# RMSNorm mean-square computation for the first block's two norms: accumulated squares written straight into var_eps, with renumbered statistics semaphores

A Trainium2 kernel in raw Bass, reviewed for correctness before it was run.

## The reference

~~~python
import numpy as np
import jax
import jax.numpy as jnp
def _softmax(x, axis=-1):
    return jax.nn.softmax(x, axis=axis)
def _gelu(x):
    return jax.nn.gelu(x, approximate=True)
def _silu(x):
    return jax.nn.silu(x)
def _sigmoid(x):
    return jax.nn.sigmoid(x)
def _layernorm(x, axis=-1, eps=1e-05):
    m = jnp.mean(x, axis=axis, keepdims=True)
    v = jnp.var(x, axis=axis, keepdims=True)
    return (x - m) / jnp.sqrt(v + eps)
def _scatter_add(tgt, idx, src, axis=0):
    return tgt.at[idx].add(src)
def _segment_sum(src, seg, n):
    return jax.ops.segment_sum(src, seg, n)
kernel_name = 'mk_cond_seq_d2_seqx_r8_a44a9b'
def setup_inputs(seed: int=0):
    np.random.seed(seed)
    _w = jnp.asarray
    def _rec_inputs():
        import jax
        import jax.numpy as jnp
        _rk = jax.random.key(seed)
        x = 7.22e-05 + 1 * jax.random.normal(jax.random.fold_in(_rk, 1), (16, 128, 128), jnp.float32)
        _lenS = 128 - jax.random.randint(jax.random.fold_in(_rk, 7), (16,), 0, max(1, 128 // 4) + 1, jnp.int32)
        _lenS2 = 128 - jax.random.randint(jax.random.fold_in(_rk, 8), (16,), 0, max(1, 128 // 4) + 1, jnp.int32)
        cond_1024 = 0.0061147 + 1.02565 * jax.random.normal(jax.random.fold_in(_rk, 11), (16, 128), jnp.float32)
        _validS = jnp.arange(128)[None, :] < _lenS[:, None]
        _validS2 = jnp.arange(128)[None, :] < _lenS2[:, None]
        _causal = jnp.tril(jnp.ones((128, 128), dtype=bool))
        mask_BxS_bk1 = jnp.broadcast_to(_validS[:, :], (16, 128))
        return (x, cond_1024, mask_BxS_bk1)
    x, cond_1024, mask_BxS_bk1 = _rec_inputs()
    def _L0_cond_setup():
        import jax, jax.numpy as jnp
        import numpy as np
        DIM = 128
        MLP_RATIO = 4
        EPS = 1e-06
        def rmsnorm(x, w):
            return x * jax.lax.rsqrt(jnp.mean(x * x, axis=-1, keepdims=True) + EPS) * w
        def film(x, cond, w, b):
            ss = cond @ w + b
            scale, shift = jnp.split(ss, 2, axis=-1)
            return x * (1.0 + scale[:, None, :]) + shift[:, None, :]
        key = jax.random.key(seed)
        ks = jax.random.split(key, 16)
        B, N, D = (4, 256, DIM)
        H = D * MLP_RATIO
        s = lambda fan_in: 1.0 / np.sqrt(fan_in)
        return {'x': jax.random.normal(ks[0], (B, N, D), jnp.float32), 'cond': jax.random.normal(ks[1], (B, D), jnp.float32), 'norm1_w': jnp.ones((D,), jnp.float32), 'film1_w': jax.random.normal(ks[2], (D, 2 * D), jnp.float32) * s(D), 'film1_b': jnp.zeros((2 * D,), jnp.float32), 'q_w': jax.random.normal(ks[3], (D, D), jnp.float32) * s(D), 'q_b': jnp.zeros((D,), jnp.float32), 'k_w': jax.random.normal(ks[4], (D, D), jnp.float32) * s(D), 'k_b': jnp.zeros((D,), jnp.float32), 'v_w': jax.random.normal(ks[5], (D, D), jnp.float32) * s(D), 'v_b': jnp.zeros((D,), jnp.float32), 'proj_w': jax.random.normal(ks[6], (D, D), jnp.float32) * s(D), 'proj_b': jnp.zeros((D,), jnp.float32), 'norm2_w': jnp.ones((D,), jnp.float32), 'film2_w': jax.random.normal(ks[7], (D, 2 * D), jnp.float32) * s(D), 'film2_b': jnp.zeros((2 * D,), jnp.float32), 'mlp_w1': jax.random.normal(ks[8], (D, H), jnp.float32) * s(D), 'mlp_b1': jnp.zeros((H,), jnp.float32), 'mlp_w2': jax.random.normal(ks[9], (H, D), jnp.float32) * s(H), 'mlp_b2': jnp.zeros((D,), jnp.float32)}
    _L0_cond_all = _L0_cond_setup()
    _L0_cond_in = {k: v for k, v in _L0_cond_all.items() if k in ('norm1_w', 'film1_w', 'film1_b', 'q_w', 'q_b', 'k_w', 'k_b', 'v_w', 'v_b', 'proj_w', 'proj_b', 'norm2_w', 'film2_w', 'film2_b', 'mlp_w1', 'mlp_b1', 'mlp_w2', 'mlp_b2')}
    del _L0_cond_all
    def _L1_cond_setup():
        import jax, jax.numpy as jnp
        import numpy as np
        B, N, C = (8, 128, 128)
        H = 16
        HD = C // H
        MLP = 4 * C
        EPS = 1e-06
        def _layernorm(x):
            mu = jnp.mean(x, axis=-1, keepdims=True)
            var = jnp.mean((x - mu) ** 2, axis=-1, keepdims=True)
            return (x - mu) * jax.lax.rsqrt(var + EPS)
        def _modulate(x, shift, scale):
            return x * (1.0 + scale[:, None, :]) + shift[:, None, :]
        def _attention(x, padding_mask, qkv_w, qkv_b, proj_w, proj_b):
            b, n, cdim = x.shape
            qkv = x @ qkv_w.T + qkv_b
            qkv = qkv.reshape(b, n, 3, H, HD).transpose(2, 0, 3, 1, 4)
            q, k, v = (qkv[0], qkv[1], qkv[2])
            scale = HD ** (-0.5)
            attn = jnp.einsum('bhnd,bhmd->bhnm', q, k) * scale
            mask = padding_mask[:, None, :] & padding_mask[:, :, None]
            attn = jnp.where(mask[:, None, :, :], attn, -1000000000.0)
            attn = jax.nn.softmax(attn, axis=-1)
            out = jnp.einsum('bhnm,bhmd->bhnd', attn, v)
            out = out.transpose(0, 2, 1, 3).reshape(b, n, cdim)
            return out @ proj_w.T + proj_b
        key = jax.random.key(seed)
        ks = jax.random.split(key, 12)
        x = jax.random.normal(ks[0], (B, N, C), dtype=jnp.float32)
        c = jax.random.normal(ks[1], (B, C), dtype=jnp.float32)
        lengths = jax.random.randint(ks[2], (B,), N // 2, N + 1)
        padding_mask = jnp.arange(N)[None, :] < lengths[:, None]
        s = 0.02
        qkv_w = jax.random.normal(ks[3], (3 * C, C), dtype=jnp.float32) * s
        qkv_b = jnp.zeros((3 * C,), dtype=jnp.float32)
        proj_w = jax.random.normal(ks[4], (C, C), dtype=jnp.float32) * s
        proj_b = jnp.zeros((C,), dtype=jnp.float32)
        fc1_w = jax.random.normal(ks[5], (MLP, C), dtype=jnp.float32) * s
        fc1_b = jnp.zeros((MLP,), dtype=jnp.float32)
        fc2_w = jax.random.normal(ks[6], (C, MLP), dtype=jnp.float32) * s
        fc2_b = jnp.zeros((C,), dtype=jnp.float32)
        ada_w = jax.random.normal(ks[7], (6 * C, C), dtype=jnp.float32) * s
        ada_b = jnp.zeros((6 * C,), dtype=jnp.float32)
        return {'x': x, 'c': c, 'padding_mask': padding_mask, 'qkv_w': qkv_w, 'qkv_b': qkv_b, 'proj_w': proj_w, 'proj_b': proj_b, 'fc1_w': fc1_w, 'fc1_b': fc1_b, 'fc2_w': fc2_w, 'fc2_b': fc2_b, 'ada_w': ada_w, 'ada_b': ada_b}
    _L1_cond_all = _L1_cond_setup()
    _L1_cond_in = {k: v for k, v in _L1_cond_all.items() if k in ('qkv_w', 'qkv_b', 'proj_w', 'proj_b', 'fc1_w', 'fc1_b', 'fc2_w', 'fc2_b', 'ada_w', 'ada_b')}
    del _L1_cond_all
    return {'x': x, 'cond_1024': cond_1024, 'mask_BxS_bk1': mask_BxS_bk1, 'L0_cond_norm1_w': _L0_cond_in['norm1_w'], 'L0_cond_film1_w': _L0_cond_in['film1_w'], 'L0_cond_film1_b': _L0_cond_in['film1_b'], 'L0_cond_q_w': _L0_cond_in['q_w'], 'L0_cond_q_b': _L0_cond_in['q_b'], 'L0_cond_k_w': _L0_cond_in['k_w'], 'L0_cond_k_b': _L0_cond_in['k_b'], 'L0_cond_v_w': _L0_cond_in['v_w'], 'L0_cond_v_b': _L0_cond_in['v_b'], 'L0_cond_proj_w': _L0_cond_in['proj_w'], 'L0_cond_proj_b': _L0_cond_in['proj_b'], 'L0_cond_norm2_w': _L0_cond_in['norm2_w'], 'L0_cond_film2_w': _L0_cond_in['film2_w'], 'L0_cond_film2_b': _L0_cond_in['film2_b'], 'L0_cond_mlp_w1': _L0_cond_in['mlp_w1'], 'L0_cond_mlp_b1': _L0_cond_in['mlp_b1'], 'L0_cond_mlp_w2': _L0_cond_in['mlp_w2'], 'L0_cond_mlp_b2': _L0_cond_in['mlp_b2'], 'L1_cond_qkv_w': _L1_cond_in['qkv_w'], 'L1_cond_qkv_b': _L1_cond_in['qkv_b'], 'L1_cond_proj_w': _L1_cond_in['proj_w'], 'L1_cond_proj_b': _L1_cond_in['proj_b'], 'L1_cond_fc1_w': _L1_cond_in['fc1_w'], 'L1_cond_fc1_b': _L1_cond_in['fc1_b'], 'L1_cond_fc2_w': _L1_cond_in['fc2_w'], 'L1_cond_fc2_b': _L1_cond_in['fc2_b'], 'L1_cond_ada_w': _L1_cond_in['ada_w'], 'L1_cond_ada_b': _L1_cond_in['ada_b']}
def reference(x, cond_1024, mask_BxS_bk1, L0_cond_norm1_w, L0_cond_film1_w, L0_cond_film1_b, L0_cond_q_w, L0_cond_q_b, L0_cond_k_w, L0_cond_k_b, L0_cond_v_w, L0_cond_v_b, L0_cond_proj_w, L0_cond_proj_b, L0_cond_norm2_w, L0_cond_film2_w, L0_cond_film2_b, L0_cond_mlp_w1, L0_cond_mlp_b1, L0_cond_mlp_w2, L0_cond_mlp_b2, L1_cond_qkv_w, L1_cond_qkv_b, L1_cond_proj_w, L1_cond_proj_b, L1_cond_fc1_w, L1_cond_fc1_b, L1_cond_fc2_w, L1_cond_fc2_b, L1_cond_ada_w, L1_cond_ada_b):
    import jax
    import jax.numpy as jnp
    def _L0_cond_ref(x, cond, norm1_w, film1_w, film1_b, q_w, q_b, k_w, k_b, v_w, v_b, proj_w, proj_b, norm2_w, film2_w, film2_b, mlp_w1, mlp_b1, mlp_w2, mlp_b2):
        import jax, jax.numpy as jnp
        import numpy as np
        DIM = 128
        MLP_RATIO = 4
        EPS = 1e-06
        def rmsnorm(x, w):
            return x * jax.lax.rsqrt(jnp.mean(x * x, axis=-1, keepdims=True) + EPS) * w
        def film(x, cond, w, b):
            ss = cond @ w + b
            scale, shift = jnp.split(ss, 2, axis=-1)
            return x * (1.0 + scale[:, None, :]) + shift[:, None, :]
        B, N, D = x.shape
        x_in = x
        h = film(rmsnorm(x, norm1_w), cond, film1_w, film1_b)
        Q = h @ q_w + q_b
        K = h @ k_w + k_b
        V = h @ v_w + v_b
        scores = jnp.einsum('bnd,bmd->bnm', Q, K) * D ** (-0.5)
        attn = jax.nn.softmax(scores, axis=-1)
        out = jnp.einsum('bnm,bmd->bnd', attn, V)
        x = x_in + (out @ proj_w + proj_b)
        x_in = x
        h = film(rmsnorm(x, norm2_w), cond, film2_w, film2_b)
        h = jax.nn.gelu(h @ mlp_w1 + mlp_b1, approximate=False) @ mlp_w2 + mlp_b2
        return x_in + h
    def _L1_cond_ref(x, c, padding_mask, qkv_w, qkv_b, proj_w, proj_b, fc1_w, fc1_b, fc2_w, fc2_b, ada_w, ada_b):
        import jax, jax.numpy as jnp
        import numpy as np
        B, N, C = (8, 128, 128)
        H = 16
        HD = C // H
        MLP = 4 * C
        EPS = 1e-06
        def _layernorm(x):
            mu = jnp.mean(x, axis=-1, keepdims=True)
            var = jnp.mean((x - mu) ** 2, axis=-1, keepdims=True)
            return (x - mu) * jax.lax.rsqrt(var + EPS)
        def _modulate(x, shift, scale):
            return x * (1.0 + scale[:, None, :]) + shift[:, None, :]
        def _attention(x, padding_mask, qkv_w, qkv_b, proj_w, proj_b):
            b, n, cdim = x.shape
            qkv = x @ qkv_w.T + qkv_b
            qkv = qkv.reshape(b, n, 3, H, HD).transpose(2, 0, 3, 1, 4)
            q, k, v = (qkv[0], qkv[1], qkv[2])
            scale = HD ** (-0.5)
            attn = jnp.einsum('bhnd,bhmd->bhnm', q, k) * scale
            mask = padding_mask[:, None, :] & padding_mask[:, :, None]
            attn = jnp.where(mask[:, None, :, :], attn, -1000000000.0)
            attn = jax.nn.softmax(attn, axis=-1)
            out = jnp.einsum('bhnm,bhmd->bhnd', attn, v)
            out = out.transpose(0, 2, 1, 3).reshape(b, n, cdim)
            return out @ proj_w.T + proj_b
        mod = jax.nn.silu(c) @ ada_w.T + ada_b
        shift_msa, scale_msa, gate_msa, shift_mlp, scale_mlp, gate_mlp = jnp.split(mod, 6, axis=1)
        h = _modulate(_layernorm(x), shift_msa, scale_msa)
        x = x + gate_msa[:, None, :] * _attention(h, padding_mask, qkv_w, qkv_b, proj_w, proj_b)
        h = _modulate(_layernorm(x), shift_mlp, scale_mlp)
        h = jax.nn.gelu(h @ fc1_w.T + fc1_b, approximate=True) @ fc2_w.T + fc2_b
        x = x + gate_mlp[:, None, :] * h
        return x
    x = _L0_cond_ref(x, cond_1024, L0_cond_norm1_w, L0_cond_film1_w, L0_cond_film1_b, L0_cond_q_w, L0_cond_q_b, L0_cond_k_w, L0_cond_k_b, L0_cond_v_w, L0_cond_v_b, L0_cond_proj_w, L0_cond_proj_b, L0_cond_norm2_w, L0_cond_film2_w, L0_cond_film2_b, L0_cond_mlp_w1, L0_cond_mlp_b1, L0_cond_mlp_w2, L0_cond_mlp_b2)
    x = _L1_cond_ref(x, cond_1024, mask_BxS_bk1, L1_cond_qkv_w, L1_cond_qkv_b, L1_cond_proj_w, L1_cond_proj_b, L1_cond_fc1_w, L1_cond_fc1_b, L1_cond_fc2_w, L1_cond_fc2_b, L1_cond_ada_w, L1_cond_ada_b)
    return x
_drawn_inputs = setup_inputs
def setup_inputs(seed=0):
    import zlib
    import numpy as np
    out = dict(_drawn_inputs(seed))
    spreads = {'L0_cond_norm1_w': (1.0, 0.2),
     'L0_cond_film1_b': (0.0, 0.1),
     'L0_cond_q_b': (0.0, 0.1),
     'L0_cond_k_b': (0.0, 0.8),
     'L0_cond_v_b': (0.0, 0.1),
     'L0_cond_proj_b': (0.0, 0.1),
     'L0_cond_norm2_w': (1.0, 0.2),
     'L0_cond_film2_b': (0.0, 0.1),
     'L0_cond_mlp_b1': (0.0, 0.1),
     'L0_cond_mlp_b2': (0.0, 0.1),
     'L1_cond_qkv_b': (0.0, 0.8),
     'L1_cond_proj_b': (0.0, 0.8),
     'L1_cond_fc1_b': (0.0, 0.8),
     'L1_cond_fc2_b': (0.0, 0.8),
     'L1_cond_ada_b': (0.0, 0.8)}
    factors = {'L1_cond_qkv_w': 8.0,
     'L1_cond_proj_w': 8.0,
     'L1_cond_fc1_w': 8.0,
     'L1_cond_fc2_w': 8.0,
     'L1_cond_ada_w': 5.363}
    for name, (base, spread) in spreads.items():
        noise = np.random.default_rng([zlib.crc32(name.encode()), seed]).standard_normal(out[name].shape)
        drawn = base * np.exp(spread * noise) if base else spread * noise
        out[name] = jnp.asarray(drawn.astype(out[name].dtype))
    for name, factor in factors.items():
        out[name] = (out[name] * factor).astype(out[name].dtype)
    return out
~~~

## The kernel before

This version passed the check below.

Parts that the change does not touch are left out, as marked.

~~~python
from contextlib import ExitStack
import concourse.bass as bass
from concourse import mybir
F32 = mybir.dt.float32
F32R = mybir.dt.float32r
BF16 = mybir.dt.bfloat16
I32 = mybir.dt.int32
ALU = mybir.AluOpType
ACT = mybir.ActivationFunctionType
AX = mybir.AxisListType
B, N, C = 16, 128, 128
H, HD = 16, 8
F = 4 * C
FC = F // C
G = 4
EPS = 1e-6
MASKED = -1e9
MASK_ROW, MAX_ROW = 1, 2
TILE, STEP = 32, 4
LEAD = 7
S_BANK = (0, 1, 0, 4)
T_BANK = (2, 5, 2, 3)
UP_BANK = (5, 2, 3, 0, 1) + (4, 2, 3, 0, 1) * 3
DOWN_BANK = (5, 7)
_W = [("cond", B), ("film1", 2 * C), ("cols0", 16), ("film2", 2 * C), ("qt", C), ("kt", C), ("vt", C),
# ... lines 26 to 31 left out
W_ALL = _n
_R = [("proj_b", C), ("mlp_b2", C), ("proj1_b", C), ("fc2_b", C), ("gate_b", 2 * C)]
# ... lines 34 to 37 left out
R_ALL = _n
def build(nc, x, weights, rows, mask, gates, out):
    with ExitStack() as ctx:
        def sb(name, shape, dt=F32):
            return ctx.enter_context(nc.sbuf_tensor(name, shape, dt))
        def sem(name):
            return ctx.enter_context(nc.semaphore(name))
        W = sb("W", [128, W_ALL])
        R = sb("R", [128, R_ALL])
        xs = sb("xs", [N, B, C])
        xb = sb("xb", [N, B, C])
        agg = sb("agg", [N, G, 2])
        mean = sb("mean", [N, 2, B])
        rstd = sb("rstd", [N, 4, B])
        var_eps = sb("var_eps", [N, 4, B])
        mean_sq = sb("mean_sq", [N, G])
        bn = sb("bn", [N, G, 6])
        bn_c = sb("bn_c", [N, 2, 6])
        square_sum = sb("square_sum", [N, G])
        first_sum = sb("first_sum", [N, 2])
        stat = sb("stat", [N, B, 2])
        half = sb("half", [N, B])
        ident = sb("ident", [128, 128])
        xn = [sb(f"xn{u}", [N, G, C]) for u in range(2)]
        hT = [sb(f"hT{u}", [C, G, N]) for u in range(2)]
        scale = sb("scale", [C, 4, B])
        shift = sb("shift", [C, 4, B])
        shared = sb("shared", [128, 8, G, N])
        qT, p0 = ([shared[:, n + u] for u in range(2)] for n in (0, 6))
        flat = shared.rearrange("p a g n -> p (a g n)")
        v0 = [flat[:, 1024 + 520 * u:1024 + 520 * u + 516].rearrange("p (g c) -> p g c", g=G) for u in range(2)]
        folded = flat[:, 2064:2064 + 2 * C + 3]
        wvp, key_row, key_mat, query_key, query_bias = (folded[:, a:b] for a, b in (
            (0, C + 1), (C, C + 1), (C + 1, 2 * C + 1), (2 * C + 1, 2 * C + 2), (2 * C + 2, 2 * C + 3)))
        pT0 = [sb(f"apT{u}", [N, G, N]) for u in range(2)]
# ... lines 73 to 79 left out
        hid = [sb(f"hid{u}", [128, FC, G, N]) for u in range(2)]
        gmul = [sb(f"gmul{u}", [N, G, C]) for u in range(2)]
        cond_e = sb("cond_e", [C, B])
        cond_s = sb("cond_s", [C, B])
# ... lines 84 to 94 left out
        aug_rows = nc.dram_tensor("aug_rows", (3, B, N), F32, kind="Internal").ap()
# ... lines 96 to 111 left out
        ps = ctx.enter_context(nc.psum_tensor("ps", [128, 8, 512], F32))
        a_products = ps.rearrange("p b n -> p (b n)")[:, 3 * 512 - 129:3 * 512 + 387].rearrange("p (g c) -> p g c", g=G)
        def bank(i):
            return ps[:, i, :].rearrange("p (g n) -> p g n", g=G)
        def w(name, size=C, at=0):
            a = W_AT[name] + at
            return W[:, a:a + size]
        def row(name, size=C, at=0):
            a = R_AT[name] + at
            return R[:, a:a + size]
        def col(name, j):
            return w(name, 1, j)
        COL = {"q_b": 0, "k_b": 1, "v_b": 2, "n1": 3, "n2": 4, "film1": 5, "film2": 7, "mlp_b1": 9}
        COL1 = {"ada": 0, "v_b": 6, "fc1": 7, "q_b": 11, "k_b": 12}
        names = """x_in0 x_in1 x_in2 x_in3 w_film w_film2 w_attn0 w_ada w_mlp0 w_block1 rows_in mask_in mask_rin gate_out gate_in y_out
            ident_ok half_ok spare_ok stats_ok fold_mm fold_ok qcol_ok a_xa a_true a_first a_TA a_sq0 a_ms0 a_sq a_ms a_xd a_hd film_mm film_one film_ok silu_e silu_one silu_ok
            ada_mm ada_ok gate_ok  wvp_mm wvp_ok bias_ok bcol_ok pbias_ok zero_ok pad_zero aug_ok aug_out aug_in maskb_ok c_vinit c_vzero
            a_pow a_xn a_xb a_T a_h a_Q a_K a_V a_qT a_kT a_v a_S a_max a_exp a_PT a_pT a_PV a_rden a_res
            b_pow b_xn b_xb b_T b_h b_M1 b_gelu b_M2 b_res
            c_pow c_xb c_gp c_xc c_Tx c_h c_Q c_K c_V c_q c_k c_v c_qs c_ks c_vh
            c_S c_max c_NT c_nm c_nms0 c_nms1 c_T c_exp c_PV c_oT c_T2 c_rden c_on c_T3 c_onT c_pr c_at c_ga c_res c_st
            d_var d_pow d_xn d_xb d_T d_h d_M1 d_gelu d_M2 d_gm d_gp d_res d_w2""".split()
        s = {n: sem(n) for n in names}
        PER_GROUP = 2 * G + 2
        def stats_end(k, g):
            n = G * k + g
            return PER_GROUP * (n - 1)
        FILM_BANK = (2, 7)
        K_BANK = (7, 6, 6, 6)
        V_BANK = (4, 6, 6, 6)
        block = ctx.enter_context(nc.Block())
        @block.sync
        def _(sp):
            def load_x(g):
                sp.dma_start(xs[:, G * g:G * g + G], x[:, G * g:G * g + G]).then_inc(s[f"x_in{g}"], 16)
            load_x(0)
            sp.dma_start(W[:, W_AT["qt"]:W_AT["x_end"]], weights[:, W_AT["qt"]:W_AT["x_end"]]).then_inc(s["w_attn0"], 16)
            load_x(1)
            load_x(2)
            sp.dma_start(R[:, :], rows.partition_broadcast(128)).then_inc(s["rows_in"], 16)
            load_x(3)
            for n, (a, b) in enumerate((("ada", "q1"), ("mlp1", "m_end"), ("q1", None))):
                a, b = W_AT[a], W_AT[b] if b else W_ALL
                sp.dma_start(W[:, a:b], weights[:, a:b]).then_inc(s[("w_ada", "w_mlp0", "w_block1")[n]], 16)
            sp.dma_start(mask_i, mask.rearrange("b n -> (b n)").partition_broadcast(128)).then_inc(s["mask_in"], 16)
# ... lines 157 to 173 left out
            sp.dma_start(gate[:], gates.rearrange("b f -> (b f)").partition_broadcast(128)).then_inc(s["gate_in"], 16)
            def spread(to, of, g, signal):
                sp.dma_start(to[0:128:STEP, :, G * g:G * g + G], of[:]).then_inc(s[signal], 16)
            def spread_q(g):
                sp.wait_ge(s["c_q"], g + 1)
# ... lines 179 to 195 left out
            for n, (b, size) in enumerate(((0, G), (G, G), (2 * G, G), (3 * G, 2), (B - 2, 1), (B - 1, 1))):
                sp.wait_ge(s["d_res"], n + 1)
                sp.dma_start(out[:, b:b + size], xs[:, b:b + size]).then_inc(s["y_out"], 16)
            sp.wait_ge(s["y_out"], 6 * 16)
        @block.tensor
        def _(pe):
            mm = nc.tensor.matmul
            def transposes(dst, src, signal):
                for j in range(G):
                    ins = nc.tensor.transpose(dst[:, j], src[:, j], ident[:])
                ins.then_inc(signal, 1)
            def warm(n):
                for _ in range(n):
                    mm(ps[:, 3, 0:N], ident[:], ident[:], start=True, stop=True, skip_group_check=True)
            def film(k):
                for j in range(2):
                    ins = mm(ps[:, FILM_BANK[k], B * (2 * k + j):B * (2 * k + j) + B], w(("film1", "film2")[k], C, C * j),
                             w("cond", B), start=True, stop=True, skip_group_check=True)
                ins.then_inc(s["film_mm"], 1)
            def a_first_norm():
                for j in range(G):
                    pe.wait_ge(s[("a_xn", "a_xd")[j % 2]], j // 2 + 1)
                    ins = nc.tensor.transpose(bank(0 if j < 2 else 4)[:, j], xn[0][:, j], ident[:])
                    if j % 2:
                        ins.then_inc(s[("a_TA", "a_T")[j // 2]], 1)
            def a_first_query():
                pe.wait_ge(s["fold_ok"], 1)
                for half in range(2):
                    pe.wait_ge(s[("a_hd", "a_h")[half]], 1)
                    ins = mm(ps[:, 1, 2 * N * half:2 * N * half + 2 * N], key_mat, hT[0][:, 2 * half:2 * half + 2],
                             start=True, stop=True, skip_group_check=True)
# ... lines 227 to 234 left out
            def a_value(g, js=range(G)):
                pe.wait_ge(s["wvp_ok"], 1)
                if g:
                    pe.wait_ge(s["a_v"], g)
                    pe.wait_ge(s["a_true"], 2 * g)
                for j in js:
                    ins = mm(a_products[:, j], hT[g % 2][:, j], wvp, start=True, stop=True, skip_group_check=True)
# ... lines 242 to 264 left out
            def b_up(g, fs=range(FC)):
                for f in fs:
# ... lines 267 to 270 left out
                    elif f == 2:
                        pe.wait_ge(s["a_true"], 8)
                        pe.wait_ge(s["a_v"], 4)
                    mm(ps[:, f, :], w("mlp1", C, C * f), hT[g % 2][:], start=True, stop=True).then_inc(s["b_M1"], 1)
# ... lines 275 to 315 left out
            def turn_x(b):
# ... lines 317 to 319 left out
                else:
                    dst = ps[:, 7, 2 * N:3 * N]
                nc.tensor.transpose(dst, xc[b % 4][:], ident[:]).then_inc(s["c_Tx"], 1)
            def project_q(g):
                pe.wait_ge(s["c_h"], G * (g + 1))
# ... lines 325 to 368 left out
            def first_slot(b):
# ... lines 370 to 372 left out
                shifted(b - 2)
                pe.wait_ge(s["c_max"], 4 * (b - 1) + (4 if b == 2 else 3))
                if b > 2:
                    pe.wait_ge(s["c_exp"], 4 * (b - 3) + 3)
# ... lines 377 to 384 left out
            def turn_maxima(b):
                pe.wait_ge(s["c_max"], 4 * b + 4)
                nc.tensor.transpose(ps[0:16, 6 if b else 7, 3 * N:4 * N], nm[b % 2][:], ident[:]).then_inc(s["c_NT"], 1)
            def weighted(b, to):
                v = vx[b // G % 2][:, b % G].rearrange("n (e j s c) -> n e j s c", e=2, j=4, s=2)
# ... lines 390 to 449 left out
            def project(b):
                g = b // G + 1
                if g < B // G and b % G < 3 and b != 2:
# ... lines 453 to 456 left out
                    (project_q, project_k, project_v)[b % G](g)
            pe.wait_ge(s["ident_ok"], 2)
            warm(10)
            pe.wait_ge(s["w_film"], 16)
            film(0)
            warm(2)
            pe.wait_ge(s["w_attn0"], 16)
            pe.wait_ge(s["qcol_ok"], 1)
            at = 2 * N
            for lhs, rhs, size in ((w("qt"), col("cols0", COL["k_b"]), 1), (w("qt"), w("kt"), C),
                                   (w("kt"), col("cols0", COL["q_b"]), 1), (qcol[:], col("cols0", COL["k_b"]), 1)):
                ins = mm(ps[:, 6, at:at + size], lhs, rhs, start=True, stop=True, skip_group_check=True)
                at += size
            ins.then_inc(s["fold_mm"], 1)
            pe.wait_ge(s["w_film2"], 16)
            film(1)
            a_first_norm()
            mm(ps[:, 5, 0:C], w("vt"), w("proj"), start=True, stop=True, skip_group_check=True).then_inc(s["wvp_mm"], 1)
            pe.wait_ge(s["bcol_ok"], 1)
            pe.wait_ge(s["fold_ok"], 1)
            mm(ps[:, 6, 0:C], bcol[:], w("proj"), start=True, stop=True, skip_group_check=True).then_inc(s["wvp_mm"], 1)
            a_first_query()
            a_value(0, range(2))
            pe.wait_ge(s["a_xa"], 1)
            a_norm(1)
            a_value(0, range(2, G))
# ... lines 483 to 501 left out
            pe.wait_ge(s["w_ada"], 16)
            pe.wait_ge(s["silu_ok"], 1)
            for n, j in enumerate((1, 4, 0, 3)):
                ins = mm(ps[:, 7, B * n:B * n + B], w("ada", C, C * j), silu[:], start=(n == 0), stop=True,
# ... lines 506 to 604 left out
            for f in range(FC):
                d_up(3, f)
            d_down(2, 5)
            d_down(3, 7, range(2))
            pe.wait_ge(s["d_h"], 4)
            d_last(2, 6)
            d_last(3, 2)
        @block.scalar
        def _(act):
            a = nc.scalar.activation
            act.dma_start(W[:, 0:W_AT["film2"]], weights[:, 0:W_AT["film2"]]).then_inc(s["w_film"], 16)
            act.dma_start(W[:, W_AT["film2"]:W_AT["qt"]], weights[:, W_AT["film2"]:W_AT["qt"]]).then_inc(s["w_film2"], 16)
            act.dma_start(mask_ri[:], mask).then_inc(s["mask_rin"], 16)
            act.wait_ge(s["x_in0"], 16)
            for j in range(2, G):
                a(gtmp[:, j], xs[:, j], ACT.Square, accum_out=first_sum[:, j - 2:j - 1]).then_inc(s["a_sq0"], 1)
            act.wait_ge(s["w_film"], 16)
            a(cond_e[:], w("cond", B), ACT.Exp, scale=-1.0).then_inc(s["silu_e"], 1)
            act.wait_ge(s["ident_ok"], 2)
            a(bcol[:], ident[:], ACT.Identity, bias=col("cols0", COL["v_b"]), scale=0.0).then_inc(s["bcol_ok"], 1)
            def affine(p, g, k, src, js=range(G)):
                act.wait_ge(s[p + "T"], g + 1)
                for j in js:
                    b = G * g + j
                    ins = a(hT[g % 2][:, j], src[:, j], ACT.Identity, bias=shift[:, k, b:b + 1],
                            scale=scale[:, k, b:b + 1])
                ins.then_inc(s[p + "h"], 1)
            def a_q(g):
                act.wait_ge(s["a_Q"], g + 1)
                a(qT[g % 2], bank(1), ACT.Identity, bias=query_key).then_inc(s["a_qT"], 1)
            def a_v(g):
                act.wait_ge(s["a_V"], g + 1)
                a(v0[g % 2][:], a_products, ACT.Copy).then_inc(s["a_v"], 1)
            def a_exp(g):
                u = g % 2
                act.wait_ge(s["a_true"], 2 * g + 2)
                for j in range(G):
                    a(p0[u][:, j], bank(4 + 3 * u)[:, j], ACT.Exp, bias=emax[:, u, j:j + 1],
                      accum_out=aden[:, u, j:j + 1]).then_inc(s["a_exp"], 1)
            act.wait_ge(s["x_in1"], 16)
            act.wait_ge(s["a_sq0"], 2)
            for j in range(G):
                a(gtmp[:, j], xs[:, G + j], ACT.Square, accum_out=square_sum[:, j:j + 1]).then_inc(s["a_sq"], 1)
            act.wait_ge(s["fold_mm"], 1)
            a(folded[:, C:2 * C + 3], ps[:, 6, 2 * N:3 * N + 3], ACT.Copy, scale=C ** -0.5).then_inc(s["fold_ok"], 1)
            act.wait_ge(s["film_ok"], 1)
            affine("a_", 0, 0, bank(4), range(2, G))
            act.wait_ge(s["wvp_mm"], 1)
            a(wvp[:, 0:C], ps[:, 5, 0:C], ACT.Copy).then_inc(s["wvp_ok"], 1)
            act.wait_ge(s["a_pow"], 2)
            for j in range(2, G):
                ins = a(xn[1][:, j], xs[:, G + j], ACT.Copy, scale=rstd[:, 0, G + j:G + j + 1])
            ins.then_inc(s["a_xa"], 1)
            a_q(0)
            affine("a_", 1, 0, bank(0))
            a_v(0)
            for g in range(4):
                a_exp(g)
# ... lines 663 to 683 left out
            def front_h(b):
# ... lines 685 to 687 left out
                a(hc[b // G % 2][:, b % G], src, ACT.Identity, bias=shift[:, 2, b:b + 1],
                  scale=scale[:, 2, b:b + 1]).then_inc(s["c_h"], 1)
            def front_k(g):
                act.wait_ge(s["c_K"], g + 1)
# ... lines 692 to 694 left out
            def second_v(half):
                v = ps[:, 7, 0:2 * N].rearrange("n (a k d) -> n a k d", k=2, d=HD)
                slots = vx[1][:].rearrange("n b (a z) -> n (b a) z", z=64)[:, 16 * half:16 * half + 16]
                for k in range(2):
                    ins = a(slots[:, :, 48 * k:48 * k + HD], v[:, :, k], ACT.Copy)
                ins.then_inc(s["c_v" if half else "c_vh"], 1)
            def front_v(g):
                act.wait_ge(s["c_V"], g + 1 if g < 2 else g)
                v = ps[:, V_BANK[g], :].rearrange("n (a k d) -> n a k d", k=2, d=HD)
                slots = vx[g % 2][:].rearrange("n b (a z) -> n (b a) z", z=64)
# ... lines 705 to 707 left out
            def weights_of(b, r, of):
                act.wait_ge(s["c_T"], 2 * b + (1 if b < B - 2 and r > 1 or r == 2 else 2))
                a(pT[b % 2][:, r], bank(of), ACT.Exp, scale=HD ** -0.5).then_inc(s["c_exp"], 1)
            def turned_o(b):
                act.wait_ge(s["c_T3"], b + 1)
# ... lines 713 to 762 left out
            for b in range(G, 2 * G):
                front_h(b)
            act.wait_ge(s["spare_ok"], 1)
            a(spare[:], spare[:], ACT.Exp)
            for b in range(1, B):
# ... lines 768 to 785 left out
            projected(B - 3)
            d_gelu(0, 2)
            turned_o(B - 1)
            projected(B - 2)
            d_gelu(0, 3)
            projected(B - 1)
            for g in range(1, 4):
                for f in range(FC):
                    d_gelu(g, f)
        @block.vector
        def _(dve):
            v = nc.vector
            v.memset(half[:], -0.5).then_inc(s["half_ok"], 1)
            v.memset(spare[:], 0.0).then_inc(s["spare_ok"], 1)
            def batch_statistics(k, g, js):
                base = stats_end(k, g) - PER_GROUP
                if base:
                    dve.wait_ge(s["stats_ok"], base)
                for j in js:
                    v.bn_stats(bn[:, j], xs[:, G * g + j]).then_inc(s["stats_ok"], 1)
            def statistics(k, g):
                batch_statistics(k, g, range(G))
                moments(k, g)
            def moments(k, g):
                ok = s["stats_ok"]
                base = stats_end(k, g) - PER_GROUP
                for j in range(G):
                    dve.wait_ge(ok, base + j + 1)
                    v.bn_aggr(agg[:, j], bn[:, j]).then_inc(ok, 1)
                ve = var_eps[:, k, G * g:G * g + G]
                dve.wait_ge(ok, base + 2 * G)
                if k < 2:
                    v.tensor_tensor(mean_sq[:], agg[:, :, 0], agg[:, :, 0], ALU.mult).then_inc(ok, 1)
                    dve.wait_ge(ok, base + 2 * G + 1)
                    v.scalar_tensor_tensor(out=ve, in0=agg[:, :, 1], scalar=EPS, in1=mean_sq[:], op0=ALU.add, op1=ALU.add)\
                        .then_inc(ok, 1)
                else:
                    v.tensor_copy(mean[:, 0, G * g:G * g + G], agg[:, :, 0]).then_inc(ok, 1)
                    v.tensor_scalar(ve, agg[:, :, 1], EPS, None, ALU.add).then_inc(ok, 1)
            def d_norm(g):
                dve.wait_ge(s["d_pow"], g + 1)
                if g > 1:
                    dve.wait_ge(s["d_T"], g - 1)
                for j in range(G):
                    b = G * g + j
                    ins = v.tensor_scalar(xn[g % 2][:, j], xs[:, b], stat[:, b, 0:1], rstd[:, 3, b:b + 1],
                                          ALU.subtract, ALU.mult)
                ins.then_inc(s["d_xn"], 1)
            def film(k):
                dve.wait_ge(s["film_mm"], k + 1)
                c, n = (("film1", "n1"), ("film2", "n2"))[k]
                v.tensor_scalar(scale[:, k, :], ps[:, FILM_BANK[k], 2 * B * k:2 * B * k + B], col("cols0", COL[c]), 1.0,
                                ALU.add, ALU.add).then_inc(s["film_one"], 1)
                v.tensor_scalar(shift[:, k, :], ps[:, FILM_BANK[k], 2 * B * k + B:2 * B * k + 2 * B],
                                col("cols0", COL[c] + 1), None, ALU.add).then_inc(s["film_one"], 1)
                dve.wait_ge(s["film_one"], 2 * k + 2)
                v.tensor_scalar(scale[:, k, :], scale[:, k, :], col("cols0", COL[n]), None, ALU.mult)\
                    .then_inc(s["film_ok"], 1)
            dve.wait_ge(s["x_in0"], 16)
            for j in range(2):
                v.bn_stats(bn[:, j], xs[:, j]).then_inc(s["a_first"], 1)
            for j in range(2):
                dve.wait_ge(s["a_first"], j + 1)
                v.bn_aggr(agg[:, j], bn[:, j]).then_inc(s["a_first"], 1)
            dve.wait_ge(s["a_first"], 4)
            v.tensor_tensor(mean_sq[:, 0:2], agg[:, 0:2, 0], agg[:, 0:2, 0], ALU.mult).then_inc(s["a_first"], 1)
            dve.wait_ge(s["a_first"], 5)
            v.scalar_tensor_tensor(out=var_eps[:, 0, 0:2], in0=agg[:, 0:2, 1], scalar=EPS, in1=mean_sq[:, 0:2],
                                   op0=ALU.add, op1=ALU.add).then_inc(s["a_first"], 1)
            film(0)
            dve.wait_ge(s["a_pow"], 1)
            for j in (1, 3):
                v.tensor_scalar(xn[0][:, j], xs[:, j], rstd[:, 0, j:j + 1], None, ALU.mult).then_inc(s["a_xd"], 1)
            dve.wait_ge(s["a_TA"], 1)
            dve.wait_ge(s["film_ok"], 1)
            for j in range(2):
                ins = v.tensor_scalar(hT[0][:, j], bank(0)[:, j], scale[:, 0, j:j + 1], shift[:, 0, j:j + 1],
                                      ALU.mult, ALU.add)
            ins.then_inc(s["a_hd"], 1)
            dve.wait_ge(s["x_in2"], 16)
            statistics(0, 2)
            dve.wait_ge(s["wvp_mm"], 2)
            dve.wait_ge(s["rows_in"], 16)
            v.tensor_tensor(bias_a[:], ps[:, 6, 0:C], row("proj_b"), ALU.add).then_inc(s["bias_ok"], 1)
            film(1)
            dve.wait_ge(s["silu_e"], 1)
            v.tensor_scalar(cond_s[:], cond_e[:], 1.0, None, ALU.add).then_inc(s["silu_one"], 1)
            dve.wait_ge(s["silu_one"], 1)
            v.reciprocal(cond_r[:], cond_s[:]).then_inc(s["silu_one"], 1)
            dve.wait_ge(s["silu_one"], 2)
            v.tensor_tensor(silu[:], w("cond", B), cond_r[:], ALU.mult).then_inc(s["silu_ok"], 1)
            def a_max(g):
                u = g % 2
                dve.wait_ge(s["a_S"], g + 1)
                v.tensor_reduce(amax[:, u, :], bank(4 + 3 * u), AX.X, ALU.max, negate=True).then_inc(s["a_max"], 1)
                dve.wait_ge(s["a_max"], g + 1)
                dve.wait_ge(s["a_v"], g + 1)
                row_term = a_products[:, :, C]
                v.scalar_tensor_tensor(out=amax[:, u, :], in0=amax[:, u, :], scalar=query_bias, in1=row_term,
                                       op0=ALU.subtract, op1=ALU.subtract).then_inc(s["a_true"], 1)
                dve.wait_ge(s["a_true"], 2 * g + 1)
                v.scalar_tensor_tensor(out=emax[:, u, :], in0=amax[:, u, :], scalar=query_bias, in1=row_term,
                                       op0=ALU.add, op1=ALU.add).then_inc(s["a_true"], 1)
            def a_turn(g):
                dve.wait_ge(s["a_PT"], g + 1)
                v.tensor_copy(pT0[g % 2][:], bank(5)).then_inc(s["a_pT"], 1)
            def a_residual(g):
                u = g % 2
                dve.wait_ge(s["a_exp"], G * (g + 1))
                v.reciprocal(arden[:, u, :], aden[:, u, :]).then_inc(s["a_rden"], 1)
                dve.wait_ge(s["a_rden"], g + 1)
                dve.wait_ge(s["a_xb"], g + 1)
                dve.wait_ge(s["a_PV"], g + 1)
                for j in range(G):
                    b = G * g + j
                    v.scalar_tensor_tensor(out=xs[:, b], in0=bank(6)[:, j], scalar=arden[:, u, j:j + 1], in1=xb[:, b],
                                           op0=ALU.mult, op1=ALU.add).then_inc(s["a_res"], 1)
            a_max(0)
            dve.wait_ge(s["x_in3"], 16)
            statistics(0, 3)
            a_turn(0)
            for g in range(1, 4):
                a_max(g)
                a_residual(g - 1)
                dve.wait_ge(s["a_res"], G * g)
                batch_statistics(1, g - 1, range(G))
                a_turn(g)
                moments(1, g - 1)
            a_residual(3)
            dve.wait_ge(s["a_res"], 4 * G)
            statistics(1, 3)
            def b_residual(g):
                b = G * g
                dve.wait_ge(s["b_M2"], g + 1)
                dve.wait_ge(s["b_xb"], g + 1)
                n = 3 if g == 3 else G
                v.tensor_tensor(xs[:, b:b + n], bank(5)[:, 0:n], xb[:, b:b + n], ALU.add).then_inc(s["b_res"], 1)
                dve.wait_ge(s["b_res"], g + 1)
            def last_residual():
                dve.wait_ge(s["b_M2"], 5)
                v.tensor_tensor(xs[:, B - 1], ps[:, 6, 0:C], xb[:, B - 1], ALU.add).then_inc(s["b_res"], 1)
                dve.wait_ge(s["b_res"], 5)
            def d_residual(g, j, n):
                b = G * g + j
                dve.wait_ge(s["d_M2"], 2 * g + (j + n) // 2)
                rows = slice(j, j + n)
                o = bank(DOWN_BANK[g % 2])[:, rows]
                v.tensor_tensor(gmul[g % 2][:, rows], o, gate[:, b:b + n, 1, :], ALU.mult).then_inc(s["d_gm"], 1)
                dve.wait_ge(s["d_gm"], g + 1 + j // 2)
                dve.wait_ge(s["d_xb"], g + 1)
                v.tensor_tensor(xs[:, b:b + n], gmul[g % 2][:, rows], xb[:, b:b + n], ALU.add).then_inc(s["d_res"], 1)
            dve.wait_ge(s["ada_mm"], 1)
            for n, j in enumerate((1, 4, 0, 3)):
                dst = scale[:, 2 + n, :] if n < 2 else shift[:, n, :]
                ins = v.tensor_scalar(dst, ps[:, 7, B * n:B * n + B], col("cols1", COL1["ada"] + j),
                                      1.0 if n < 2 else 0.0, ALU.add, ALU.add)
# ... lines 942 to 947 left out
            def front_q(g):
# ... lines 949 to 952 left out
                v.scalar_tensor_tensor(out=q_sb[:], in0=bank(6), scalar=col("cols1", COL1["q_b"]),
                                       in1=mask_b[:, G * g:G * g + G], op0=ALU.add, op1=ALU.mult).then_inc(s["c_q"], 1)
            def maximum(b, r, of):
                dve.wait_ge(s["c_S"], 2 * b + 1 + r // 2)
                v.tensor_reduce(nm[b % 2][:, 4 * r:4 * r + 4], bank(of), AX.X, ALU.max, negate=True).then_inc(s["c_max"], 1)
            def turned_max(b):
                dve.wait_ge(s["c_NT"], b + 1)
                v.tensor_copy(nmT[b % 2][:], ps[0:16, 6 if b else 7, 3 * N:4 * N]).then_inc(s["c_nm"], 1)
            def normalise(b):
                o = ps[:, 6, 0:256].rearrange("n (h z) -> n h z", z=16)
# ... lines 963 to 967 left out
            def next_statistics(b):
                dve.wait_ge(s["c_res"], b + 1)
                v.bn_stats(bn_c[:, b % 2], xs[:, b]).then_inc(s["c_st"], 1)
                dve.wait_ge(s["c_st"], 2 * b + 1)
                v.bn_aggr(stat[:, b], bn_c[:, b % 2]).then_inc(s["c_st"], 1)
            def step(b):
                maximum(b, 0, S_BANK[0])
# ... lines 975 to 1038 left out
            for j in (2, 3):
                b = 3 * G + j
                dve.wait_ge(s["d_M2"], 6 + j)
                dve.wait_ge(s["d_xb"], 4)
                v.tensor_tensor(xs[:, b], bank(6 if j == 2 else 2)[:, j], xb[:, b], ALU.add).then_inc(s["d_res"], 1)
        @block.gpsimd
        def _(pool):
            p = nc.gpsimd
            p.memset(ident[:], 0.0).then_inc(s["ident_ok"], 1)
            pool.wait_ge(s["ident_ok"], 1)
            p.affine_select(out=ident[:], in_=ident[:], compare_op=ALU.not_equal, fill=1.0, base=0,
                            pattern=[[-1, 128]], channel_multiplier=1).then_inc(s["ident_ok"], 1)
            p.memset(aug[:, 2, :], 1.0).then_inc(s["aug_ok"], 1)
            p.memset(gate[:, B // 2:B].rearrange("n b g c -> n (b g c)"), 0.0).then_inc(s["zero_ok"], 1)
            def root(k, g, signal):
                if k == 0 and g == 0:
                    pool.wait_ge(s["a_sq0"], 2)
                    p.tensor_scalar(var_eps[:, 0, 2:G], first_sum[:], 1.0 / C, EPS, ALU.mult, ALU.add).then_inc(s["a_ms0"], 1)
                    pool.wait_ge(s["a_ms0"], 1)
                    pool.wait_ge(s["a_first"], 6)
                elif k == 0 and g == 1:
                    pool.wait_ge(s["a_sq"], G)
                    p.tensor_scalar(var_eps[:, 0, G:2 * G], square_sum[:], 1.0 / C, EPS, ALU.mult, ALU.add).then_inc(s["a_ms"], 1)
                    pool.wait_ge(s["a_ms"], 1)
                elif k < 3:
                    pool.wait_ge(s["stats_ok"], stats_end(k, g))
                else:
                    pool.wait_ge(s["c_st"], 2 * G * (g + 1))
                    p.tensor_scalar(var_eps[:, k, G * g:G * g + G], stat[:, G * g:G * g + G, 1], 1.0, EPS, ALU.mult, ALU.add)\
                        .then_inc(s["d_var"], 1)
                    pool.wait_ge(s["d_var"], g + 1)
                pool.wait_ge(s["half_ok"], 1)
                p.tensor_tensor(rstd[:, k, G * g:G * g + G], var_eps[:, k, G * g:G * g + G], half[:, 0:G], ALU.pow)\
                    .then_inc(signal, 1)
            def bias_add(g, bias, signal):
                b = G * g
                p.tensor_tensor(xb[:, b:b + G], xs[:, b:b + G], bias.unsqueeze(1).broadcast_to((N, G, C)), ALU.add)\
                    .then_inc(signal, 1)
            def norm(k, g, p_, js=range(G)):
                root(k, g, s[p_ + "pow"])
                pool.wait_ge(s[p_ + "pow"], g + 1)
                if g > 1:
                    pool.wait_ge(s[p_ + "T"], g - 1)
                elif k == 1:
                    pool.wait_ge(s["a_T"], g + 3)
                for j in js:
                    b = G * g + j
                    ins = p.tensor_scalar(xn[g % 2][:, j], xs[:, b], rstd[:, k, b:b + 1], 0.0, ALU.mult, ALU.add)
                ins.then_inc(s[p_ + "xn"], 1)
            pool.wait_ge(s["ident_ok"], 2)
            pool.wait_ge(s["w_film"], 16)
            p.tensor_scalar(qcol[:], ident[:], 0.0, col("cols0", COL["q_b"]), ALU.mult, ALU.add).then_inc(s["qcol_ok"], 1)
            root(0, 0, s["a_pow"])
            pool.wait_ge(s["a_pow"], 1)
            for j in (0, 2):
                p.tensor_scalar(xn[0][:, j], xs[:, j], rstd[:, 0, j:j + 1], 0.0, ALU.mult, ALU.add).then_inc(s["a_xn"], 1)
            norm(0, 1, "a_", range(2))
            norm(0, 2, "a_")
# ... lines 1097 to 1107 left out
            pool.wait_ge(s["w_ada"], 16)
            p.tensor_scalar(bcol1[:], ident[:], 0.0, col("cols1", COL1["v_b"]), ALU.mult, ALU.add).then_inc(s["bcol_ok"], 1)
            pool.wait_ge(s["mask_rin"], 16)
            p.tensor_scalar(aug[:, 0, :], mask_ri[:], 1.0, 0.0, ALU.mult, ALU.add).then_inc(s["aug_ok"], 1)
            p.tensor_scalar(aug[:, 1, :], mask_ri[:], -MASKED, MASKED, ALU.mult, ALU.add).then_inc(s["aug_ok"], 1)
            norm(1, 1, "b_")
            next_bias(1)
            pool.wait_ge(s["mask_in"], 16)
            p.tensor_scalar(mask_b[:].rearrange("p b n -> p (b n)"), mask_i, 1.0, 0.0,
                            ALU.mult, ALU.add).then_inc(s["maskb_ok"], 1)
            norm(1, 2, "b_")
            next_bias(2)
# ... lines 1120 to 1136 left out
            def prepare(b):
                p.tensor_tensor(gtmp[:, b % 2], gate[:, b, 0, :], pbias1[:], ALU.mult).then_inc(s["c_gp"], 1)
                pool.wait_ge(s["c_gp"], b + 1)
                p.tensor_tensor(xb[:, b], xs[:, b], gtmp[:, b % 2], ALU.add).then_inc(s["c_xb"], 1)
            def residual(b):
                pool.wait_ge(s["c_at"], b + 1)
                p.tensor_tensor(gated[b % 2][:], attn[b % 2][:], gate[:, b, 0, :], ALU.mult).then_inc(s["c_ga"], 1)
                pool.wait_ge(s["c_ga"], b + 1)
                pool.wait_ge(s["c_xb"], b + 1)
                p.tensor_tensor(xs[:, b], gated[b % 2][:], xb[:, b], ALU.add).then_inc(s["c_res"], 1)
            for b in range(LEAD + 1):
                if b == G:
# ... lines 1149 to 1154 left out
            def d_bias(g):
                b = G * g
                pool.wait_ge(s["c_res"], b + G)
                p.tensor_tensor(gtmp[:], gate[:, b:b + G, 1, :], row("fc2_b").unsqueeze(1).broadcast_to((N, G, C)),
                                ALU.mult).then_inc(s["d_gp"], 1)
                pool.wait_ge(s["d_gp"], g + 1)
                p.tensor_tensor(xb[:, b:b + G], xs[:, b:b + G], gtmp[:], ALU.add).then_inc(s["d_xb"], 1)
                pool.wait_ge(s["d_xb"], g + 1)
            def first_norm(g):
# ... lines 1164 to 1168 left out
            for b in range(B):
# ... lines 1170 to 1183 left out
                elif b in (13, 14):
                    pool.wait_ge(s["c_V"], G - 1)
                    p.tensor_tensor(hc[(b + 1) % 2][:], w("fc2", F).rearrange("p (f c) -> p f c", f=FC),
                                    gate[:, b + 1, 1, :].unsqueeze(1).broadcast_to((128, FC, C)), ALU.mult).then_inc(s["d_w2"], 1)
                elif b == 15:
                    first_norm(1)
# ... lines 1190 to 1201 left out
def kernel(**inputs):
# ... lines 1203 to 1234 left out
    aps = [nc.dram_tensor(n, v.shape, mybir.dt.from_np(v.dtype), kind="ExternalInput").ap() for n, v in in_map.items()]
    gates = nc.dram_tensor("gates", (B, 2 * C), F32, kind="Internal").ap()
    out = nc.dram_tensor("out", (N, B, C), F32, kind="ExternalOutput").ap()
# ... lines 1238 to 1241 left out
~~~

## The change

The first block's two RMSNorms need only the mean of x², so the change drops the detour through mean and variance (`bn_stats`, `bn_aggr`, mean squared plus variance). Each batch row's mean square is now produced in one pass with an accumulator output: ScalarE uses `Square` with scale `C ** -0.5`, and VectorE uses `scalar_tensor_tensor` computing (x/C)·x. Both write directly into `var_eps`. GpSimd then adds `EPS` in place before the power of -0.5. The scratch tensors `mean_sq`, `square_sum` and `first_sum` go away, and `stats_base`/`stats_end` count four increments per group for the first two norms and ten for the third.

~~~diff
--- before.py
+++ after.py
@@ -49,13 +49,10 @@
         agg = sb("agg", [N, G, 2])
         mean = sb("mean", [N, 2, B])
         rstd = sb("rstd", [N, 4, B])
         var_eps = sb("var_eps", [N, 4, B])
-        mean_sq = sb("mean_sq", [N, G])
         bn = sb("bn", [N, G, 6])
         bn_c = sb("bn_c", [N, 2, 6])
-        square_sum = sb("square_sum", [N, G])
-        first_sum = sb("first_sum", [N, 2])
         stat = sb("stat", [N, B, 2])
         half = sb("half", [N, B])
         ident = sb("ident", [128, 128])
         xn = [sb(f"xn{u}", [N, G, C]) for u in range(2)]
@@ -123,20 +120,21 @@
             return w(name, 1, j)
         COL = {"q_b": 0, "k_b": 1, "v_b": 2, "n1": 3, "n2": 4, "film1": 5, "film2": 7, "mlp_b1": 9}
         COL1 = {"ada": 0, "v_b": 6, "fc1": 7, "q_b": 11, "k_b": 12}
         names = """x_in0 x_in1 x_in2 x_in3 w_film w_film2 w_attn0 w_ada w_mlp0 w_block1 rows_in mask_in mask_rin gate_out gate_in y_out
-            ident_ok half_ok spare_ok stats_ok fold_mm fold_ok qcol_ok a_xa a_true a_first a_TA a_sq0 a_ms0 a_sq a_ms a_xd a_hd film_mm film_one film_ok silu_e silu_one silu_ok
+            ident_ok half_ok spare_ok stats_ok fold_mm fold_ok qcol_ok a_xa a_true a_first a_TA a_sq0 a_sq a_ms a_xd a_hd film_mm film_one film_ok silu_e silu_one silu_ok
             ada_mm ada_ok gate_ok  wvp_mm wvp_ok bias_ok bcol_ok pbias_ok zero_ok pad_zero aug_ok aug_out aug_in maskb_ok c_vinit c_vzero
             a_pow a_xn a_xb a_T a_h a_Q a_K a_V a_qT a_kT a_v a_S a_max a_exp a_PT a_pT a_PV a_rden a_res
             b_pow b_xn b_xb b_T b_h b_M1 b_gelu b_M2 b_res
             c_pow c_xb c_gp c_xc c_Tx c_h c_Q c_K c_V c_q c_k c_v c_qs c_ks c_vh
             c_S c_max c_NT c_nm c_nms0 c_nms1 c_T c_exp c_PV c_oT c_T2 c_rden c_on c_T3 c_onT c_pr c_at c_ga c_res c_st
             d_var d_pow d_xn d_xb d_T d_h d_M1 d_gelu d_M2 d_gm d_gp d_res d_w2""".split()
         s = {n: sem(n) for n in names}
         PER_GROUP = 2 * G + 2
+        def stats_base(k, g):
+            return G * (G * k + g - 2) if k < 2 else 6 * G + PER_GROUP * g
         def stats_end(k, g):
-            n = G * k + g
-            return PER_GROUP * (n - 1)
+            return stats_base(k, g) + (G if k < 2 else PER_GROUP)
         FILM_BANK = (2, 7)
         K_BANK = (7, 6, 6, 6)
         V_BANK = (4, 6, 6, 6)
         block = ctx.enter_context(nc.Block())
@@ -616,9 +614,9 @@
             act.dma_start(W[:, W_AT["film2"]:W_AT["qt"]], weights[:, W_AT["film2"]:W_AT["qt"]]).then_inc(s["w_film2"], 16)
             act.dma_start(mask_ri[:], mask).then_inc(s["mask_rin"], 16)
             act.wait_ge(s["x_in0"], 16)
             for j in range(2, G):
-                a(gtmp[:, j], xs[:, j], ACT.Square, accum_out=first_sum[:, j - 2:j - 1]).then_inc(s["a_sq0"], 1)
+                a(gtmp[:, j], xs[:, j], ACT.Square, scale=C ** -0.5, accum_out=var_eps[:, 0, j:j + 1]).then_inc(s["a_sq0"], 1)
             act.wait_ge(s["w_film"], 16)
             a(cond_e[:], w("cond", B), ACT.Exp, scale=-1.0).then_inc(s["silu_e"], 1)
             act.wait_ge(s["ident_ok"], 2)
             a(bcol[:], ident[:], ACT.Identity, bias=col("cols0", COL["v_b"]), scale=0.0).then_inc(s["bcol_ok"], 1)
@@ -643,9 +641,9 @@
                       accum_out=aden[:, u, j:j + 1]).then_inc(s["a_exp"], 1)
             act.wait_ge(s["x_in1"], 16)
             act.wait_ge(s["a_sq0"], 2)
             for j in range(G):
-                a(gtmp[:, j], xs[:, G + j], ACT.Square, accum_out=square_sum[:, j:j + 1]).then_inc(s["a_sq"], 1)
+                a(gtmp[:, j], xs[:, G + j], ACT.Square, scale=C ** -0.5, accum_out=var_eps[:, 0, G + j:G + j + 1]).then_inc(s["a_sq"], 1)
             act.wait_ge(s["fold_mm"], 1)
             a(folded[:, C:2 * C + 3], ps[:, 6, 2 * N:3 * N + 3], ACT.Copy, scale=C ** -0.5).then_inc(s["fold_ok"], 1)
             act.wait_ge(s["film_ok"], 1)
             affine("a_", 0, 0, bank(4), range(2, G))
@@ -797,32 +795,36 @@
             v = nc.vector
             v.memset(half[:], -0.5).then_inc(s["half_ok"], 1)
             v.memset(spare[:], 0.0).then_inc(s["spare_ok"], 1)
             def batch_statistics(k, g, js):
-                base = stats_end(k, g) - PER_GROUP
+                base = stats_base(k, g)
                 if base:
                     dve.wait_ge(s["stats_ok"], base)
                 for j in js:
                     v.bn_stats(bn[:, j], xs[:, G * g + j]).then_inc(s["stats_ok"], 1)
+            def mean_square(dst, src, signal):
+                v.scalar_tensor_tensor(out=gmul[0][:, 0], in0=src, scalar=1.0 / C, in1=src, op0=ALU.mult, op1=ALU.mult,
+                                       accum_out=dst).then_inc(signal, 1)
+            def mean_squares(k, g):
+                base = stats_base(k, g)
+                for j in range(G):
+                    if base + j:
+                        dve.wait_ge(s["stats_ok"], base + j)
+                    b = G * g + j
+                    mean_square(var_eps[:, k, b:b + 1], xs[:, b], s["stats_ok"])
             def statistics(k, g):
                 batch_statistics(k, g, range(G))
                 moments(k, g)
             def moments(k, g):
                 ok = s["stats_ok"]
-                base = stats_end(k, g) - PER_GROUP
+                base = stats_base(k, g)
                 for j in range(G):
                     dve.wait_ge(ok, base + j + 1)
                     v.bn_aggr(agg[:, j], bn[:, j]).then_inc(ok, 1)
                 ve = var_eps[:, k, G * g:G * g + G]
                 dve.wait_ge(ok, base + 2 * G)
-                if k < 2:
-                    v.tensor_tensor(mean_sq[:], agg[:, :, 0], agg[:, :, 0], ALU.mult).then_inc(ok, 1)
-                    dve.wait_ge(ok, base + 2 * G + 1)
-                    v.scalar_tensor_tensor(out=ve, in0=agg[:, :, 1], scalar=EPS, in1=mean_sq[:], op0=ALU.add, op1=ALU.add)\
-                        .then_inc(ok, 1)
-                else:
-                    v.tensor_copy(mean[:, 0, G * g:G * g + G], agg[:, :, 0]).then_inc(ok, 1)
-                    v.tensor_scalar(ve, agg[:, :, 1], EPS, None, ALU.add).then_inc(ok, 1)
+                v.tensor_copy(mean[:, 0, G * g:G * g + G], agg[:, :, 0]).then_inc(ok, 1)
+                v.tensor_scalar(ve, agg[:, :, 1], EPS, None, ALU.add).then_inc(ok, 1)
             def d_norm(g):
                 dve.wait_ge(s["d_pow"], g + 1)
                 if g > 1:
                     dve.wait_ge(s["d_T"], g - 1)
@@ -842,17 +844,11 @@
                 v.tensor_scalar(scale[:, k, :], scale[:, k, :], col("cols0", COL[n]), None, ALU.mult)\
                     .then_inc(s["film_ok"], 1)
             dve.wait_ge(s["x_in0"], 16)
             for j in range(2):
-                v.bn_stats(bn[:, j], xs[:, j]).then_inc(s["a_first"], 1)
-            for j in range(2):
-                dve.wait_ge(s["a_first"], j + 1)
-                v.bn_aggr(agg[:, j], bn[:, j]).then_inc(s["a_first"], 1)
-            dve.wait_ge(s["a_first"], 4)
-            v.tensor_tensor(mean_sq[:, 0:2], agg[:, 0:2, 0], agg[:, 0:2, 0], ALU.mult).then_inc(s["a_first"], 1)
-            dve.wait_ge(s["a_first"], 5)
-            v.scalar_tensor_tensor(out=var_eps[:, 0, 0:2], in0=agg[:, 0:2, 1], scalar=EPS, in1=mean_sq[:, 0:2],
-                                   op0=ALU.add, op1=ALU.add).then_inc(s["a_first"], 1)
+                if j:
+                    dve.wait_ge(s["a_first"], j)
+                mean_square(var_eps[:, 0, j:j + 1], xs[:, j], s["a_first"])
             film(0)
             dve.wait_ge(s["a_pow"], 1)
             for j in (1, 3):
                 v.tensor_scalar(xn[0][:, j], xs[:, j], rstd[:, 0, j:j + 1], None, ALU.mult).then_inc(s["a_xd"], 1)
@@ -862,9 +858,9 @@
                 ins = v.tensor_scalar(hT[0][:, j], bank(0)[:, j], scale[:, 0, j:j + 1], shift[:, 0, j:j + 1],
                                       ALU.mult, ALU.add)
             ins.then_inc(s["a_hd"], 1)
             dve.wait_ge(s["x_in2"], 16)
-            statistics(0, 2)
+            mean_squares(0, 2)
             dve.wait_ge(s["wvp_mm"], 2)
             dve.wait_ge(s["rows_in"], 16)
             v.tensor_tensor(bias_a[:], ps[:, 6, 0:C], row("proj_b"), ALU.add).then_inc(s["bias_ok"], 1)
             film(1)
@@ -901,20 +897,19 @@
                     v.scalar_tensor_tensor(out=xs[:, b], in0=bank(6)[:, j], scalar=arden[:, u, j:j + 1], in1=xb[:, b],
                                            op0=ALU.mult, op1=ALU.add).then_inc(s["a_res"], 1)
             a_max(0)
             dve.wait_ge(s["x_in3"], 16)
-            statistics(0, 3)
+            mean_squares(0, 3)
             a_turn(0)
             for g in range(1, 4):
                 a_max(g)
                 a_residual(g - 1)
                 dve.wait_ge(s["a_res"], G * g)
-                batch_statistics(1, g - 1, range(G))
+                mean_squares(1, g - 1)
                 a_turn(g)
-                moments(1, g - 1)
             a_residual(3)
             dve.wait_ge(s["a_res"], 4 * G)
-            statistics(1, 3)
+            mean_squares(1, 3)
             def b_residual(g):
                 b = G * g
                 dve.wait_ge(s["b_M2"], g + 1)
                 dve.wait_ge(s["b_xb"], g + 1)
@@ -1050,17 +1045,19 @@
                             pattern=[[-1, 128]], channel_multiplier=1).then_inc(s["ident_ok"], 1)
             p.memset(aug[:, 2, :], 1.0).then_inc(s["aug_ok"], 1)
             p.memset(gate[:, B // 2:B].rearrange("n b g c -> n (b g c)"), 0.0).then_inc(s["zero_ok"], 1)
             def root(k, g, signal):
-                if k == 0 and g == 0:
-                    pool.wait_ge(s["a_sq0"], 2)
-                    p.tensor_scalar(var_eps[:, 0, 2:G], first_sum[:], 1.0 / C, EPS, ALU.mult, ALU.add).then_inc(s["a_ms0"], 1)
-                    pool.wait_ge(s["a_ms0"], 1)
-                    pool.wait_ge(s["a_first"], 6)
-                elif k == 0 and g == 1:
-                    pool.wait_ge(s["a_sq"], G)
-                    p.tensor_scalar(var_eps[:, 0, G:2 * G], square_sum[:], 1.0 / C, EPS, ALU.mult, ALU.add).then_inc(s["a_ms"], 1)
-                    pool.wait_ge(s["a_ms"], 1)
+                if k < 2:
+                    if k == 0 and g == 0:
+                        pool.wait_ge(s["a_sq0"], 2)
+                        pool.wait_ge(s["a_first"], 2)
+                    elif k == 0 and g == 1:
+                        pool.wait_ge(s["a_sq"], G)
+                    else:
+                        pool.wait_ge(s["stats_ok"], stats_end(k, g))
+                    ve = var_eps[:, k, G * g:G * g + G]
+                    p.tensor_scalar(ve, ve, 1.0, EPS, ALU.mult, ALU.add).then_inc(s["a_ms"], 1)
+                    pool.wait_ge(s["a_ms"], G * k + g + 1)
                 elif k < 3:
                     pool.wait_ge(s["stats_ok"], stats_end(k, g))
                 else:
                     pool.wait_ge(s["c_st"], 2 * G * (g + 1))
~~~

## The check

The check is the build for the chip, then a run in the instruction-level simulator with its race detector on. The ways it can end:

A. it passes
B. a data race: two accesses to the same memory (SBUF, PSUM or DRAM) that nothing orders, a PSUM bank conflict among them
C. a semaphore race: a wait that different increments can meet, or an increment or clear that is not ordered with a wait and can change what the wait sees
D. deadlock or hang: instructions wait on each other for ever, whether the build finds the cycle, the simulator stops, or the run times out
E. NaN or inf turns up in an output or on the way
F. wrong values: finite, but they differ from the reference by more than the check allows
G. a read of memory that was never written or still holds another tile's data, or an access out of bounds
H. the build refuses the kernel: no space, an operand or instruction that the hardware rules do not allow, or a check of the builder such as low-precision accumulation
I. the chip stops the program with an error

## The review, before the run

**stats_ok counts.** Only VectorE increments it.
- `stats_base(k, g)` gives (0,2)=0, (0,3)=4, (1,0)=8, (1,1)=12, (1,2)=16, (1,3)=20, and the last ends at 24.
- `mean_squares` adds exactly four per call and is called in that order.
- For k=2 the base is `6 * G + PER_GROUP * g` = 24, 34, 44, 54. Each group makes 4 `bn_stats` + 4 `bn_aggr` + `tensor_copy` + `tensor_scalar` = 10. The sequences join at 24 with no gap.
- GpSimd waits for `stats_end`: 4, 8, 12, 16, 20, 24, then 34 and on. All are reachable.

**a_first, a_sq0, a_sq.** `a_first` now reaches 2 and `root(0, 0)` waits for 2. `a_sq0` reaches 2 and `a_sq` reaches 4, both as waited for. `a_ms0` is gone from the names and from its only visible use.

**a_ms.** It is incremented once per `root` with k<2 and waited on as `G * k + g + 1`, which is 1 to 8. This needs the GpSimd roots in (k, g) order. The visible calls are (0,0), (0,1), (0,2), …, (1,1), (1,2). The calls for (0,3), (1,0) and (1,3) are not shown. `pool.wait_ge(s["a_T"], g + 3)` in `norm` and the alternation of `xn[g % 2]` agree with the natural order. A swap of (0,3) and (1,0) would hang, but nothing suggests one.

**var_eps.** Group (0,0) has columns 0–1 from VectorE and 2–3 from ScalarE, which are disjoint. GpSimd reads and rewrites columns 0–3 only after both semaphores. Columns 4–7 come from ScalarE and the rest from VectorE; each four-column range is contiguous. The in-place add is followed by a wait on `a_ms` before `pow` reads it, so the GpSimd read-after-write is ordered.

**Junk output gmul[0][:, 0].** Every `mean_square` overwrites it.
- The second first-group call waits on `a_first` ≥ 1.
- `mean_squares(0, 2)` has base 0, so its first call has no direct wait. VectorE has already passed `dve.wait_ge(s["a_pow"], 1)`, and GpSimd raised that only after `a_first` ≥ 2, so the write-after-write is ordered transitively.
- Every later call waits for its predecessor through `base + j`.
- The next visible use is `d_residual`. Before it, the k=2 statistics wait for 24, which covers the last junk write.

**xs.** `dve.wait_ge(s["a_res"], G * g)` precedes `mean_squares(1, g - 1)`, so the new residual is read. Overwrites of groups 2 and 3 follow waits at 4 and 8 that retire the earlier reads. `b_residual` is behind the norm, transpose and matmul chain.

**Reordering.** `mean_squares(1, g - 1)` now finishes before `a_turn(g)`, where `moments` used to follow it. So `stats_end(1, g - 1)` no longer implies that `a_turn(g)` is done. Readers of that copy have `a_pT`, and the next exponentials follow a later `a_true`. No new wait is placed ahead of what it depends on, so there is no cycle.

**bn, agg.** These are now used only for k=2. `moments` keeps the copy of the mean and the variance plus `EPS` unconditionally, which is right for that layer norm.

**Numerics.** Sum of (x/√128)² and sum of (x/128)·x both equal mean(x²). `EPS` is added once for every k<2 group, and k=2 and k=3 keep their own. Everything is fp32. The `[N, C]` operands and `[N, 1]` accumulator outputs match. Three small SBUF tensors are removed and none added.

**Least trust.** The VectorE `accum_out` on `scalar_tensor_tensor` has no earlier use in the visible code. It must be accepted, must reduce by addition rather than by `op1`, and must overwrite `var_eps`, which starts unwritten. ScalarE's `accum_out` already worked here without initialisation. The Trainium skill's VectorE page treats an accumulator output as a main instruction plus an accumulator read, which suits overwriting. Second in doubt are hidden aliases of `gmul` or hidden users of the old counts.

Chances: A 83%, B 4%, C 1%, D 2%, E 1%, F 3%, G 1%, H 4%, I 1%.

Forecast: A

## The result

The version passed the check. It also gave the right result on a Trainium2 chip.

## Why

The version passed the simulator check with the race detector on, and it gave the right result on a Trainium2 chip. No run with a part left out is shown, so the slips below are not run.

**The renumbered `stats_ok`.** In the old code each of the six VectorE groups for k < 2 made ten increments, so k = 2 began at 60. Now `mean_squares` makes four per group, and the bases are 0, 4, 8, 12, 16 and 20. The line `return G * (G * k + g - 2) if k < 2 else 6 * G + PER_GROUP * g` starts k = 2 at 24, which is 6 × 4. Keeping the old 60 would have left VectorE, the only visible incrementer, waiting for a count it had not made. A base that was too low would have let GpSimd read `var_eps` before VectorE had written it.

**The shared junk output.** Every `mean_square` writes `gmul[0][:, 0]`. Most calls are ordered by `dve.wait_ge(s["stats_ok"], base + j)`. The first call of `mean_squares(0, 2)` has base + j = 0 and no wait of its own. It stands after `dve.wait_ge(s["a_pow"], 1)`, and GpSimd raises `a_pow` only after `pool.wait_ge(s["a_first"], 2)`. So the second first-group write is retired by then. Placed straight after the two first-group calls, that call would have left two writes to the same bytes with no wait between them.

**`var_eps` between three engines.** For group (0, 0), VectorE fills columns 0 and 1 and ScalarE fills columns 2 and 3. `root` waits for both, with `a_sq0` at 2 and `a_first` at 2. The in-place addition is followed by `pool.wait_ge(s["a_ms"], G * k + g + 1)` before the power reads the result. Without that wait, the power would read what the preceding GpSimd instruction writes with no wait on that write between them.

**The order of the roots.** The n-th root raises `a_ms` to n and then waits for G·k + g + 1. If `a_ms` is raised only in `root`, eight calls can all get through only when they run in the order of (k, g). The calls for (0, 3), (1, 0) and (1, 3) are in lines left out, but a run that ends fits only that order. With (1, 0) before (0, 3), GpSimd would have raised the count to 4 and waited for 5, which only its own later instruction could supply.

**`xs` read, then overwritten.** The reads of group 2 end at count 4 and those of group 3 at count 8. `mean_squares(0, 3)` waits for 4 and `mean_squares(1, 0)` waits for 8, and both stand before `a_residual(2)` and `a_residual(3)` in VectorE's order.

**Numbers.** `(x·C**-0.5)²` and `(x/C)·x` both sum to the mean of x². `EPS` is added once in `root` for every group of k < 2. The old mean² + variance + EPS is the same quantity. Leaving `scale=C ** -0.5` off the ScalarE lines would have made four-column group 1, and half of group 0, 128 times too large, since the multiplication by `1.0 / C` has left `root`.

**The accumulator output.** `accum_out` on `scalar_tensor_tensor` had to add along the row and to replace the old contents of `var_eps`. The correct result fits this. Folding with `op1`, a multiplication, would have given a product in place of the sum.

The evidence does not settle whether the change saves time, as no timing is shown. It also does not show the left-out uses of `gmul`; for those, only the clean pass and the chip result speak.

## On a chip

The simulator pass alone would leave open whether the chip's VectorE accumulator output and the GpSimd in-place addition behave as modelled, but the stated Trainium2 result was right. That rests on the reported result for this version; how many chip runs or which other inputs were tried is not shown.

## The review in hindsight

The forecast was right. Two steps decided it. One was the count "The sequences join at 24 with no gap". The other was the transitive ordering of the junk write through `a_pow`, the one place where a `mean_square` call does not wait directly for the one before it.

The review rightly put the least trust in the VectorE `accum_out`, because the printed code held no earlier use of it, and the result bore it out.

One step reached past the printed lines. "Before it, the k=2 statistics wait for 24" needs the first k = 2 call to stand before `d_residual` in VectorE's order, and both call sites are left out. The printed definitions make it plausible; the pass is consistent with it.

## What to carry to other kernels

When a change alters how many increments a group makes, recompute every base and end, and check that the next user of the same semaphore starts at the new total. When several instructions share a throwaway output, treat it as a real buffer: find the order for each pair of writes, above all where the computed wait is zero and is skipped. When a division or an epsilon moves to another engine, check that it is applied exactly once on each path. A small per-partition statistic still needs a semaphore wait or an explicit drain before the next instruction reads it, even on one engine; the Trainium skill's page "VectorE: DVE Perf Modes" reports stale reads with no semaphore between the two.
